# Moving the last early scale broadcast to another PSUM bank, starting the next unit's first transpose earlier, and reordering the hand-over from attention to the gate phase

A Trainium2 kernel in raw Bass, reviewed for correctness before it was run.

## The reference

~~~python
import numpy as np
import jax
import jax.numpy as jnp
def _softmax(x, axis=-1):
    return jax.nn.softmax(x, axis=axis)
def _gelu(x):
    return jax.nn.gelu(x, approximate=True)
def _silu(x):
    return jax.nn.silu(x)
def _sigmoid(x):
    return jax.nn.sigmoid(x)
def _layernorm(x, axis=-1, eps=1e-05):
    m = jnp.mean(x, axis=axis, keepdims=True)
    v = jnp.var(x, axis=axis, keepdims=True)
    return (x - m) / jnp.sqrt(v + eps)
def _scatter_add(tgt, idx, src, axis=0):
    return tgt.at[idx].add(src)
def _segment_sum(src, seg, n):
    return jax.ops.segment_sum(src, seg, n)
kernel_name = 'mk_flamingo_gated_d1_seqx_r4_b1c8b3'
def setup_inputs(seed: int=0):
    np.random.seed(seed)
    _w = jnp.asarray
    def _rec_inputs():
        import jax
        import jax.numpy as jnp
        _rk = jax.random.key(seed)
        x = 7.22e-05 + 1 * jax.random.normal(jax.random.fold_in(_rk, 1), (16, 128, 512), jnp.float32)
        _lenS = 128 - jax.random.randint(jax.random.fold_in(_rk, 7), (16,), 0, max(1, 128 // 4) + 1, jnp.int32)
        _lenS2 = 128 - jax.random.randint(jax.random.fold_in(_rk, 8), (16,), 0, max(1, 128 // 4) + 1, jnp.int32)
        _ctx_512P = jax.random.normal(jax.random.fold_in(_rk, 11), (16, 16, 128), jnp.float32)
        _ctx_512c = jax.random.dirichlet(jax.random.fold_in(_rk, 511), 0.3 * jnp.ones((16,), jnp.float32), (16, 128))
        _ctx_512t = jnp.einsum('bsk,bkd->bsd', _ctx_512c, _ctx_512P)
        _ctx_512t = _ctx_512t * jax.lax.rsqrt(jnp.mean(jnp.square(_ctx_512t)) + 1e-12) * 0.953939
        ctx_512 = -0.000514642 + 1.00011 * (_ctx_512t + 0.3 * jax.random.normal(jax.random.fold_in(_rk, 611), (16, 128, 128), jnp.float32))
        _g = jax.random.normal(jax.random.fold_in(_rk, 9001), (2, 1), jnp.float32)
        _g = jnp.sign(_g) * jnp.maximum(jnp.abs(_g), 1.0) + (_g == 0) * 1.0
        g_xattn = _g[0]
        g_ffn = _g[1]
        return (x, ctx_512, g_xattn, g_ffn)
    x, ctx_512, g_xattn, g_ffn = _rec_inputs()
    def _L0_xattn_setup():
        import jax, jax.numpy as jnp
        import numpy as np
        import math
        NUM_Q_HEADS = 32
        NUM_KV_HEADS = 8
        key = jax.random.key(seed)
        k1, k2, k3 = jax.random.split(key, 3)
        B, S, E = (2, 512, 512)
        kv_E = NUM_KV_HEADS * (E // NUM_Q_HEADS)
        q = jax.random.normal(k1, (B, S, E), dtype=jnp.float32)
        k = jax.random.normal(k2, (B, S, kv_E), dtype=jnp.float32)
        v = jax.random.normal(k3, (B, S, kv_E), dtype=jnp.float32)
        return {'q': q, 'k': k, 'v': v}
    _L0_xattn_all = _L0_xattn_setup()
    _L0_xattn_in = {k: v for k, v in _L0_xattn_all.items() if k in ()}
    del _L0_xattn_all
    def _L0_ffn_setup():
        import jax, jax.numpy as jnp
        import numpy as np
        EPS = 1e-05
        def fwht(x):
            orig_shape = x.shape
            n = orig_shape[-1]
            x = x.reshape(-1, n)
            h = 1
            while h < n:
                x = x.reshape(-1, n // (2 * h), 2, h)
                a, b = (x[:, :, 0, :], x[:, :, 1, :])
                x = jnp.stack([a + b, a - b], axis=2).reshape(-1, n)
                h *= 2
            return (x * (1.0 / np.sqrt(n))).reshape(orig_shape)
        def act_quant(x):
            scale = 127.0 / jnp.clip(jnp.max(jnp.abs(x), axis=-1, keepdims=True), EPS)
            q = jnp.clip(jnp.round(x * scale), -128.0, 127.0) / scale
            return x + jax.lax.stop_gradient(q - x)
        def weight_quant(w):
            scale = jnp.clip(jnp.mean(jnp.abs(w)), EPS)
            q = jnp.clip(jnp.round(w / scale), -1.0, 1.0) * scale
            return w + jax.lax.stop_gradient(q - w)
        def h_bitlinear(x, w):
            xq = act_quant(fwht(x))
            wq = weight_quant(w)
            return jnp.einsum('bsh,oh->bso', xq, wq)
        key = jax.random.key(seed)
        k1, k2, k3, k4 = jax.random.split(key, 4)
        H, I = (512, 2048)
        B, S = (2, 512)
        hidden_states = jax.random.normal(k1, (B, S, H), dtype=jnp.float32)
        w_gate = jax.random.normal(k2, (I, H), dtype=jnp.float32) * 0.02
        w_up = jax.random.normal(k3, (I, H), dtype=jnp.float32) * 0.02
        w_down = jax.random.normal(k4, (H, I), dtype=jnp.float32) * 0.02
        return {'hidden_states': hidden_states, 'w_gate': w_gate, 'w_up': w_up, 'w_down': w_down}
    _L0_ffn_all = _L0_ffn_setup()
    _L0_ffn_in = {k: v for k, v in _L0_ffn_all.items() if k in ('w_gate', 'w_up', 'w_down')}
    del _L0_ffn_all
    return {'x': x, 'ctx_512': ctx_512, 'g_xattn': g_xattn, 'g_ffn': g_ffn, 'L0_ffn_w_gate': _L0_ffn_in['w_gate'], 'L0_ffn_w_up': _L0_ffn_in['w_up'], 'L0_ffn_w_down': _L0_ffn_in['w_down']}
def reference(x, ctx_512, g_xattn, g_ffn, L0_ffn_w_gate, L0_ffn_w_up, L0_ffn_w_down):
    import jax
    import jax.numpy as jnp
    def _L0_xattn_ref(q, k, v):
        import jax, jax.numpy as jnp
        import numpy as np
        import math
        NUM_Q_HEADS = 32
        NUM_KV_HEADS = 8
        B, S, E = q.shape
        H, KV = (NUM_Q_HEADS, NUM_KV_HEADS)
        D = E // H
        G = H // KV
        scale = math.sqrt(D)
        qh = q.reshape(B, S, KV, G, D).transpose(0, 2, 3, 1, 4)
        kh = k.reshape(B, S, KV, D).transpose(0, 2, 1, 3)
        vh = v.reshape(B, S, KV, D).transpose(0, 2, 1, 3)
        scores = jnp.einsum('bkgsd,bktd->bkgst', qh, kh) / scale
        weights = jax.nn.softmax(scores, axis=-1)
        out = jnp.einsum('bkgst,bktd->bkgsd', weights, vh)
        return out.transpose(0, 3, 1, 2, 4).reshape(B, S, E)
    def _L0_ffn_ref(hidden_states, w_gate, w_up, w_down):
        import jax, jax.numpy as jnp
        import numpy as np
        EPS = 1e-05
        def fwht(x):
            orig_shape = x.shape
            n = orig_shape[-1]
            x = x.reshape(-1, n)
            h = 1
            while h < n:
                x = x.reshape(-1, n // (2 * h), 2, h)
                a, b = (x[:, :, 0, :], x[:, :, 1, :])
                x = jnp.stack([a + b, a - b], axis=2).reshape(-1, n)
                h *= 2
            return (x * (1.0 / np.sqrt(n))).reshape(orig_shape)
        def act_quant(x):
            scale = 127.0 / jnp.clip(jnp.max(jnp.abs(x), axis=-1, keepdims=True), EPS)
            q = jnp.clip(jnp.round(x * scale), -128.0, 127.0) / scale
            return x + jax.lax.stop_gradient(q - x)
        def weight_quant(w):
            scale = jnp.clip(jnp.mean(jnp.abs(w)), EPS)
            q = jnp.clip(jnp.round(w / scale), -1.0, 1.0) * scale
            return w + jax.lax.stop_gradient(q - w)
        def h_bitlinear(x, w):
            xq = act_quant(fwht(x))
            wq = weight_quant(w)
            return jnp.einsum('bsh,oh->bso', xq, wq)
        gate = h_bitlinear(hidden_states, w_gate)
        up = h_bitlinear(hidden_states, w_up)
        return h_bitlinear(jax.nn.silu(gate) * up, w_down)
    x = x + jnp.tanh(g_xattn[0]) * _L0_xattn_ref(_layernorm(x, axis=-1), ctx_512, ctx_512)
    x = x + jnp.tanh(g_ffn[0]) * _L0_ffn_ref(_layernorm(x, axis=-1), L0_ffn_w_gate, L0_ffn_w_up, L0_ffn_w_down)
    return x
_drawn_inputs = setup_inputs
def setup_inputs(seed=0):
    import zlib
    import numpy as np
    out = dict(_drawn_inputs(seed))
    spreads = {}
    factors = {}
    for name, (base, spread) in spreads.items():
        noise = np.random.default_rng([zlib.crc32(name.encode()), seed]).standard_normal(out[name].shape)
        drawn = base * np.exp(spread * noise) if base else spread * noise
        out[name] = jnp.asarray(drawn.astype(out[name].dtype))
    for name, factor in factors.items():
        out[name] = (out[name] * factor).astype(out[name].dtype)
    return out
~~~

## The kernel before

This version passed the check below.

Parts that the change does not touch are left out, as marked.

~~~python
from contextlib import ExitStack
import concourse.bass as bass
from concourse import mybir
F32 = mybir.dt.float32
F32R = mybir.dt.float32r
BF16 = mybir.dt.bfloat16
ALU = mybir.AluOpType
ACT = mybir.ActivationFunctionType
AX_X = mybir.AxisListType.X
P = 128
NB = 16
E = 512
NKV, G, D = 8, 4, 16
NH = NKV * G
HALF = NH // 2
ROWS = 2 * D
SLOT = 32
QUARTERS = 4
LEAD = 7
CHUNK = 4
I = 2048
NC = I // P
NJ = E // P
UB = 4
NU = NB // UB
UT = UB * P
T8 = P // NC
NG = UT // T8
NCH = 12
NGU = 8
GS = 3
CH = 2048
EPS = 1e-5
MAGIC = 12582912.0
C_E = float(E) ** -0.5
C_I = float(I) ** -0.5
QMAX = 127.0
# ... lines 38 to 54 left out
def flamingo_block(nc, x, k_t, v, w, gates, ident, had, had16, g_mask, g_mask_t, t_mask, out):
    with ExitStack() as ctx:
        def sb(name, shape, dt):
            return ctx.enter_context(nc.sbuf_tensor(name, shape, dt))
        sems = {}
        def sem(name):
            if name not in sems:
                sems[name] = ctx.enter_context(nc.semaphore(name))
            return sems[name]
        ps = ctx.enter_context(nc.psum_tensor("ps", [P, 8, 512], F32))
        x_all = sb("x_all", [P, NB, E], F32)
        wst = sb("wst", [P, 25600], F32)
        with nc.sbuf_tensor("reg", [P, 16384], F32) as reg:
            pass
        y_split = nc.sbuf_tensor("y_split", [P, 8, 512], F32R)
# ... lines 70 to 75 left out
        DOWN_AT = (14336, 15360, 0, 2048, 1024, 4096, 5120, 6144)
        RAW_AT = (0, 1, 2, 3, 4, 5, 6, 11, 12, 13, 14, 15, 7, 8, 9, 10)
# ... lines 78 to 110 left out
        X = wst[:, 12288:20480].rearrange("p (g c t) -> p g c t", g=NG, c=NC)
# ... lines 112 to 116 left out
        RING = 4
# ... lines 118 to 120 left out
        Z = reg_rest[:, 4096:12288].rearrange("p (g a) -> p g a", g=NG)
# ... lines 122 to 160 left out
        C_BANKS = 2
        M_BANK = ps[:, 6, 0:256].bitcast(BF16)
        LONE = QUARTERS * NB - 6
# ... lines 164 to 169 left out
        FIRST_TURN, FIRST_HAD, SECOND_TURN = (0, 3, 6, 9), (2, 5, 8, 11), (6, 9, 12, 15)
        INPUT_PEAK, INPUT_ROUND = {3: 0, 6: 1, 9: 2, 12: 3}, {4: 0, 7: 1, 10: 2, 13: 3}
        PEAKS = {5: 0, 8: 1, 11: 2}
        Y_BANKS, Z_BANKS = (4, 5, 3), (6, 7)
        LAST_DVE, LAST_ACT = (0, 2, 4, 6), (1, 3, 5, 7)
        AHEAD = 11
        KEPT_FILL = {14: (11, 16)}
        LAST_PEAKS = {5: 0, 7: 1, 9: 2, 11: 3, 13: 4, 14: 5}
        KEPT_OUT = {3: 1, 5: 2, 6: 3}
        DOWN_TO, KEPT_TO, LAST_TO = (7, 4, 5, 2), (0, 1, 2, 6), (7, 0, 1, 2)
        ABS_DVE = {b: (3 * b,) for b in range(5)}
        ABS_ACT = {**{b: (3 * b + 1, 3 * b + 2) for b in range(5)}, 5: (15,)}
        SHIFT = {7: (0, 1), 8: (2,), 9: (3, 4), 10: (5,), 11: (6, 7), 12: (8,), 13: (9, 10), 14: (11,), 15: (12, 13)}
        SIGN = {8: (0, 1), 9: (2,), 10: (3, 4), 11: (5,), 12: (6, 7), 13: (8,), 14: (9, 10), 15: (11,)}
        SIGN_LAST = {3: 21, 5: 22, 7: 23}
        SIGN_LATE = {2: 12, 3: 13, 5: 14, 6: 15}
        DOWN_ACT, DOWN_DVE = {0: 16, 1: 18, 4: 20, 5: 22}, {0: 17, 2: 19, 4: 21, 5: 23}
        EARLY_TURN = {7: 0, 9: 1, 11: 2, 13: 3}
        EARLY_HAD = {8: 0, 10: 1, 12: 2, 14: 3}
        EARLY_SECOND = {9: 0, 11: 1, 13: 2, 15: 3}
        MIDDLE = 6
        FIRST_DMA = 5
        SECOND_UNIT = {13: (0, 1), 15: (2, 3)}
        FRONTS = {5: 0, 7: 1, 9: 2, 11: 3}
        EARLY = range(7, 14)
        G_PLACE = 5
        ROUND_ACT = {9: 0, 11: 1}
        G_BANKS = (0, 2)
        U_BANKS = (1, 3, 6)
        T_BANK = ps[:, 7, :]
        O_BANK = ps[:, 6, :]
        def had_bank(b):
            return O_BANK if b in EARLY else T_BANK
        block = ctx.enter_context(nc.Block())
        def attention(step):
            for b in range(17):
                step(b)
        def exists(n):
            return 0 <= n < NB
        def m_count(n):
            return 16 * len(range(FIRST_DMA + (n - FIRST_DMA) % 2, n + 1, 2))
        def m_ready(eng, n):
            if n < FIRST_DMA:
                eng.wait_ge(sem("mt_done"), n + 1)
            else:
                eng.wait_ge(sem(f"m_in{n % 2}"), m_count(n))
        @block.sync
        def _(sp):
            def load_keys(c, heads=range(NKV)):
                for kv in heads:
                    i, a = kv % 4, kv // 4
                    sp.dma_start(kpad[c % 2][32 * i + D * a:32 * i + D * a + D, :, a, :],
                                 k_t.rearrange("(d k) (b t) -> k d b t", k=NKV, b=NB)[kv, :, CHUNK * c:CHUNK * c + CHUNK, :]
# ... lines 223 to 259 left out
            def turn_maxima(n):
                sp.wait_ge(sem("ms"), 5 * n + 5)
                sp.wait_ge(sem("cols_done"), QUARTERS * (n - 1))
                sp.dma_start_transpose(m_t[n % 2].rearrange("p (g q) -> p g q", g=G), m_parts).then_inc(sem(f"m_in{n % 2}"), 16)
            def more_keys(c):
                sp.wait_ge(sem("cols_done"), QUARTERS * CHUNK * (c - 1))
                load_keys(c)
                sp.wait_ge(sem("v_set"), c)
                load_values(c)
            more_keys(2)
            for b in range(FIRST_DMA - 1, NB):
                if b == 8:
                    more_keys(3)
                if b == 12:
                    sp.wait_ge(sem("cols_done"), 3 * CHUNK * QUARTERS)
                    sp.wait_ge(sem("pv_done"), 2 * 3 * CHUNK)
                    load_down(18)
# ... lines 277 to 279 left out
                if exists(b + 1):
                    turn_maxima(b + 1)
            sp.wait_ge(sem("cols_done"), NB * QUARTERS)
            sp.wait_ge(sem("v_set"), NB // CHUNK)
            sp.wait_ge(sem("tq_done"), NB)
# ... lines 285 to 315 left out
        def _(pool):
            pool.memset(ones_f[:, :], 1.0).then_inc(sem("ones_set"), 1)
            pool.memset(mhalf[:, :], -0.5).then_inc(sem("mhalf_set"), 1)
            pool.memset(m_magic[:, :], -MAGIC).then_inc(sem("mhalf_set"), 1)
# ... lines 320 to 362 left out
            def split_max(n):
                if not exists(n):
                    return
                pool.wait_ge(sem("max_done"), 2 * (QUARTERS * n + QUARTERS))
                if n > FIRST_DMA:
                    pool.wait_ge(sem(f"m_in{(n - 1) % 2}"), m_count(n - 1))
# ... lines 369 to 373 left out
                ones = ones_f[:, 0:NH].rearrange("p (g i a) -> p g i a", g=G, i=4)
                pool.tensor_tensor(part[0], nm, ones, ALU.mult).then_inc(step, 1)
                pool.wait_ge(step, base + 1)
                pool.tensor_tensor(m_rest, nm, part[0], ALU.subtract).then_inc(step, 1)
                pool.wait_ge(step, base + 2)
                pool.tensor_tensor(part[1], m_rest, ones, ALU.mult).then_inc(step, 1)
                pool.wait_ge(step, base + 3)
                pool.tensor_tensor(m_rest, m_rest, part[1], ALU.subtract).then_inc(step, 1)
                pool.wait_ge(step, base + 4)
                pool.tensor_tensor(part[2], m_rest, ones, ALU.mult).then_inc(step, 1)
            def add_attention(n, kvh):
                if not exists(n):
                    return
                pool.wait_ge(sem("fin_done"), 2 * n + kvh + 1)
                xv = x_all[:, n, :].rearrange("p (d h) -> p d h", d=D)[:, :, HALF * kvh:HALF * kvh + HALF]
                pool.tensor_tensor(xv, xv, att[kvh], ALU.add).then_inc(sem(f"x1_done{kvh}"), 1)
# ... lines 390 to 405 left out
            def early_scales(tb):
                pool.wait_ge(sem("f_c"), 4 * tb + 4)
                reach(pool, sem("f_t2"), tb)
                pool.tensor_scalar(diag[:, :], ident_f[:, :], f_max[:, 4:5], None, ALU.mult).then_inc(sem("f_dg"), 1)
                pool.tensor_scalar(m8_first[:, tb, :], t8m[:, :], f_max[:, 5:6], None, ALU.mult).then_inc(sem("f_dg"), 1)
            def butterflies(tb):
# ... lines 412 to 420 left out
                pool.tensor_tensor(x4[:, :, 1, :], b4[:, :, 0, :], b4[:, :, 1, :], ALU.subtract).then_inc(sem("f_b2"), 1)
            def step(b):
                split_max(b + 1)
                rsqrt_q(b + 4)
# ... lines 425 to 492 left out
        def _(pe):
# ... lines 494 to 539 left out
            def column_pair(b, j):
                c, a = QUARTERS * b + j, j // 2
                if c == LONE:
                    pe.wait_ge(sem("max_done"), 2 * QUARTERS * NB)
                for k in range(2):
                    pe.wait_ge(sem("exp_done"), c + k - (1 if c + k == LONE else 2))
                    for m, i in enumerate((2 * k, 2 * k + 1)):
                        pe.matmul(ps[:, column_bank(c + k) + m, :], kpad[b // CHUNK % 2][strip(i), b % CHUNK, a, :],
# ... lines 548 to 554 left out
            def weigh(n, kvh):
                if not exists(n):
                    return
                if kvh == 0 and n % CHUNK == 0:
                    pe.wait_ge(sem("v_set"), n // CHUNK + 1)
                pe.wait_ge(sem("exp_done"), QUARTERS * n + 2 * kvh + 2)
                reach(pe, sem("oev_done"), 2 * n + kvh)
                if kvh == 0 and n in EARLY_HAD and n in EARLY:
                    pe.wait_ge(sem("f_hc"), EARLY_HAD[n] + 1)
                if kvh == 0 and n in EARLY_TURN:
                    pe.wait_ge(sem("f_xt"), EARLY_TURN[n] + 1)
                if kvh == (1 if n in EARLY else 0) and exists(n + 3):
                    pe.wait_ge(sem("qt_done"), n + 4)
                if kvh == 1 and n + 1 < FIRST_DMA:
                    pe.wait_ge(sem("mt_done"), n + 2)
                if kvh == 1 and n == MIDDLE:
                    pe.wait_ge(sem("wsum_done"), 1)
                for l in range(4):
                    last = pe.matmul(O_BANK[SLOT * l:SLOT * l + SLOT, :], v_pad[n // CHUNK % 2][:, n % CHUNK, 4 * kvh + l, :],
                                     probs[:, 4 * kvh + l, :], start=True, stop=True, tile_position=(0, SLOT * l))
                last.then_inc(sem("pv_done"), 1)
            def turn_out(n, kvh):
                if not exists(n):
                    return
                pe.wait_ge(sem("oev_done"), 2 * n + kvh + 1)
                reach(pe, sem("fin_done"), 2 * n + kvh)
                if kvh == 0 and n + 1 in EARLY_HAD and n + 1 not in EARLY:
                    pe.wait_ge(sem("f_hc"), EARLY_HAD[n + 1] + 1)
                if kvh == 1 and n + 1 in EARLY_SECOND:
                    pe.wait_ge(sem("f_sg"), EARLY_SECOND[n + 1] + 1)
                for g in range(G):
                    last = pe.transpose(T_BANK[:, P * g:P * g + P], o_t[kvh][:, P * g:P * g + P], ident_f[:, :])
                last.then_inc(sem("to_done"), 1)
            def partial_sums():
                pe.wait_ge(sem("oev_done"), 2 * MIDDLE + 1)
                pe.wait_ge(sem("abs_act"), 11)
                pe.wait_ge(sem("abs_dve"), 5)
                pe.matmul(O_BANK[:, 256:256 + 2 * NGU], ones_f[:, :], part[:, 0:2 * NGU], start=True, stop=True
                          ).then_inc(sem("psum_done"), 1)
            def turn_max(n):
                if n == MIDDLE + 1:
                    partial_sums()
                if n >= FIRST_DMA:
                    return
                pe.wait_ge(sem("ms"), 5 * n + 5)
                if n == 0:
                    pe.wait_ge(sem("identb_set"), 1)
                if n > 0:
                    pe.wait_ge(sem("oev_done"), 2 * n - 1)
                else:
                    pe.wait_ge(sem("qt_done"), 3)
                for g in range(G):
                    last = pe.transpose(M_BANK[:, P * g:P * g + P], m_parts[:, P * g:P * g + P], ident_b[:, :])
                last.then_inc(sem("tm_done"), 1)
            def turn_queries(n):
# ... lines 610 to 613 left out
                else:
                    pe.wait_ge(sem("qn_done") if n < 4 else sem("qp_done"), n if n < 4 else n - 3)
                if n == 3:
                    pe.wait_ge(sem("mt_done"), 1)
# ... lines 618 to 621 left out
                elif n > 3:
                    pe.wait_ge(sem("oev_done"), 2 * (n - 3) + (1 if n - 3 in EARLY else 0))
                for j in range(NJ):
                    last = pe.transpose(O_BANK[:, P * j:P * j + P], q_norm[n % 2][:, P * j:P * j + P], ident_f[:, :])
                last.then_inc(sem("tq_done"), 1)
            def early_turn(b):
                tb = EARLY_TURN[b]
                pe.wait_ge(sem("f_b2"), 2 * tb + 2)
                pe.wait_ge(sem("oev_done"), 2 * b)
                for j in range(NJ):
                    last = pe.transpose(O_BANK[:, P * j:P * j + P], xn_first[tb][:, P * j:P * j + P], ident_f[:, :])
                last.then_inc(sem("f_t1"), 1)
            def early_had(b):
                tb = EARLY_HAD[b]
                if tb == 0:
                    pe.wait_ge(sem("const_in"), 16 * 5)
                pe.wait_ge(sem("f_xt"), tb + 1)
                if b in EARLY:
                    pe.wait_ge(sem("oev_done"), 2 * b)
                else:
                    pe.wait_ge(sem("fin_done"), 2 * b - 2)
                for j in range(NJ):
                    last = pe.matmul(had_bank(b)[:, P * j:P * j + P], xn_t[:, P * j:P * j + P], had_f[:, :], start=True, stop=True)
                last.then_inc(sem("f_h"), 1)
            def early_second(b):
                tb = EARLY_SECOND[b]
                pe.wait_ge(sem("f_dg"), 2 * tb + 2)
                pe.wait_ge(sem("fin_done"), 2 * b - 1)
                pe.matmul(T_BANK[:, 256:256 + P], ones_f[:, :], diag[:, :], start=True, stop=True).then_inc(sem("f_t2"), 1)
            def early_groups():
                pe.wait_ge(sem("f_dg"), 2 * UB)
                for tb in range(UB):
                    last = pe.matmul(ps[0:NG, G_PLACE, 0:T8], gm[:, (UB - 1 - tb) * (P // T8):(UB - 1 - tb) * (P // T8) + NG],
                                     m8_first[:, tb, :], start=(tb == 0), stop=(tb == UB - 1))
                last.then_inc(sem("gm_done"), 1)
            def last_steps():
                b = NB - 2
                quarter(b, 0)
                weigh(b - 1, 1)
                early_had(b)
                quarter(b, 1)
                turn_out(b - 1, 0)
                column_pair(b, 2)
                weigh(b, 0)
                turn_out(b - 1, 1)
                b = NB - 1
                column_pair(b, 0)
                weigh(b - 1, 1)
                turn_out(b - 1, 0)
                column_pair(b, 2)
                weigh(b, 0)
                early_second(b)
                turn_out(b - 1, 1)
            def step(b):
                quarter(b, 0)
                weigh(b - 1, 1)
# ... lines 678 to 694 left out
            def down_sum():
                pe.wait_ge(sem("fin_done"), 2 * NB)
                pe.wait_ge(sem("abs_act"), 11 + 4)
                pe.wait_ge(sem("abs_dve"), 5 + 4)
                pe.matmul(T_BANK[:, 0:8], ones_f[:, :], part[:, 2 * NGU:2 * NCH], start=True, stop=True).then_inc(sem("wsum_pe"), 1)
            def first_turn(n, tb):
                reach(pe, sem("f_b2"), n.times(2, 2))
                reach(pe, sem("f_xt"), n.times(1))
# ... lines 703 to 712 left out
            def second_turn(n, tb):
# ... lines 714 to 719 left out
                pe.matmul(ps[0:NG, 2, 384 + T8 * tb:384 + T8 * tb + T8], gm[:, (UB - 1 - tb) * (P // T8):(UB - 1 - tb) * (P // T8) + NG], m8u[:, :],
                          start=True, stop=True).then_inc(sem("f_t2"), 1)
            turn_queries(0)
            spin(3)
            quarter(-2, 1)
            quarter(-2, 2)
            quarter(-2, 3)
            quarter(-1, 0)
            turn_queries(1)
            spin(2)
            quarter(-1, 1)
            spin(1)
            quarter(-1, 2)
            spin(1)
            quarter(-1, 3)
            turn_queries(2)
            spin(2)
            turn_max(0)
            spin(4)
            for b in range(NB - 2):
                step(b)
            last_steps()
            def batch(u, tb):
                return Index(u.reg, UB * u.const + tb, UB)
            def quantise_input(u, step):
                for tb in range(UB):
                    if step == FIRST_TURN[tb]:
                        first_turn(batch(u, tb), tb)
                    if step == FIRST_HAD[tb]:
                        first_had(batch(u, tb))
                    if step == SECOND_TURN[tb]:
                        second_turn(batch(u, tb), tb)
            def rows(u, chain, ob, m, name, banks, used):
                n = len(banks)
                if ob >= n:
                    pe.wait_ge(sem(used), u.times(NC, ob + 1 - n))
                elif chain is not None and banks[ob] > 5:
                    pe.wait_ge(sem("z_out"), chain.times(16, 16))
                for j in range(NJ):
                    last = pe.matmul(ps[:, banks[ob % n], :], tern_gu[:, ob // 2, m, j, P * (ob % 2):P * (ob % 2) + P],
                                     q1_t[:, j, :], start=(j == 0), stop=(j == NJ - 1))
                last.then_inc(sem(name), 1)
            def gate_up(u, chain=None, first=False):
                for tb in range(UB):
                    reach(pe, sem(f"q1_in{tb}"), u.times(16, 16))
                for ob in range(NC):
                    if ob == 1:
                        reach(pe, sem("f_sg"), u.times(UB, UB))
# ... lines 768 to 772 left out
                    if first and ob == 2:
                        pe.wait_ge(sem("oev_done"), 2 * NB)
                        turn_out(NB - 1, 1)
                        pe.wait_ge(sem("exp_done"), QUARTERS * NB)
                        early_groups()
                    if first and ob == 8:
                        down_sum()
                    if first and ob % 2 == 0:
                        pe.wait_ge(sem("signed"), ob + 2)
                    if ob < NC - 1:
                        rows(u, chain, ob, 0, "g_done", G_BANKS, "gs_done")
                    if chain is not None and ob == 7:
                        chain_back(chain)
                    if ob == NC - 2:
                        rows(u, chain, NC - 1, 0, "g_done", G_BANKS, "gs_done")
                    rows(u, chain, ob, 1, "u_done", U_BANKS, "h_done")
                    if chain is not None and ob == 4:
                        reach_apart(pe, sem("ones_set"),
                                    (sem("mz_done"), chain.times(8, 8)),
                                    (sem("y_low"), chain.times(16, 16)))
                        pe.transpose(ps[0:NG, 4, 0:P], mz[:, :], ident_f[:, :]).then_inc(sem("c_t1"), 1)
            def chain_back(u):
                reach_apart(pe, sem("ones_set"), (sem("c_qs"), u.times(2, 2)))
                pe.transpose(ps[:, 5, 0:NG], diag[0:NG, :], ident_f[0:NG, 0:NG])
                for tb in range(UB):
                    last = pe.matmul(ps[:, 5, NG + T8 * tb:NG + T8 * tb + T8], gmt[:, tb, :], cz[:, 4, :],
                                     start=True, stop=True)
                last.then_inc(sem("c_t2"), 1)
            def transform(u, nxt):
                reach(pe, sem("h_done"), u.times(NC, NC))
                for s in range(18):
                    if s < 16:
                        if s > 2:
                            pe.wait_ge(sem("y_low"), u.times(16, s - 2))
                        for k in range(4):
                            last = pe.matmul(ps[:, Y_BANKS[s % 3], P * k:P * k + P],
                                             X[:, 4 * s + k, :, :].rearrange("p c t -> p (c t)"), had_f[:, :],
                                             start=True, stop=True)
                        last.then_inc(sem("a2_done"), 1)
                    if s > 1:
                        z = s - 2
                        reach(pe, sem("y_low"), u.times(16, z + 1))
                        if z > 1:
                            pe.wait_ge(sem("z_out"), u.times(16, z - 1))
                        elif z == 0:
                            pe.wait_ge(sem("had16_set"), 1)
                            pe.wait_ge(sem("su_kept"), u.times(1, 1))
                        pe.matmul(ps[:, Z_BANKS[z % 2], :], had16_r[:, :], y_high[z % RING],
                                  start=True, stop=False)
                        pe.matmul(ps[:, Z_BANKS[z % 2], :], had16_r[:, :], y_low[z % RING],
                                  start=False, stop=True).then_inc(sem("b2_done"), 1)
                        if nxt is None and z in KEPT_FILL:
                            project_kept(0, *KEPT_FILL[z])
# ... lines 826 to 847 left out
            def project_last(u):
                for tb in range(UB):
# ... lines 850 to 854 left out
                    product(LAST_TO[tb], tb, q2_last, 0, NC).then_inc(sem("d_done"), 1)
            pe.wait_ge(sem("exp_done"), QUARTERS * NB - 1)
            pe.wait_ge(sem("max_done"), 2 * QUARTERS * NB)
            gate_up(Index(None, 0), first=True)
            pe.wait_ge(sem("fin_done"), 2 * NB)
            pe.wait_ge(sem("f_su"), 1)
            with pe.Fori(0, NU - 2) as i:
# ... lines 862 to 866 left out
            gate_up(last_u, kept_u)
            pe.wait_ge(sem("gs_done"), last_u.times(NC, NC - 1))
            project_kept(0, 0, AHEAD)
            transform(last_u, None)
# ... lines 871 to 882 left out
        def _(act):
# ... lines 884 to 890 left out
            act.wait_ge(sem("ones_set"), 1)
            act.copy(q_b[:, 0:1], ones_f[:, 0:1]).then_inc(sem("woken"), 1)
            act.wait_ge(sem("ident_in"), 16)
            act.dma_start(x_all[:, 2:4, :], x[2:4].rearrange("b t e -> t b e")).then_inc(sem("x_in0"), 16)
            act.copy(ident_b[:, :], ident_f[:, :]).then_inc(sem("identb_set"), 1)
            def exp(n, j):
                if not exists(n):
# ... lines 898 to 902 left out
                act.activation(probs[:, 2 * j:2 * j + 2, :], ps[:, bank:bank + 2, :], ACT.Exp,
                               scale=D ** -0.5).then_inc(sem("exp_done"), 1)
            def copy_out(n, kvh):
                if not exists(n):
                    return
                act.wait_ge(sem("pv_done"), 2 * n + kvh + 1)
                reach(act, sem("to_done"), 2 * n + kvh - 1)
                act.copy(o_t[kvh], O_BANK).then_inc(sem("oev_done"), 1)
            def copy_max(n):
                if n >= FIRST_DMA:
                    return
                act.wait_ge(sem("tm_done"), n + 1)
                reach(act, sem("cols_done"), QUARTERS * (n - 1))
                act.copy(m_t[n % 2], M_BANK).then_inc(sem("mt_done"), 1)
            def copy_queries(n):
                if not exists(n):
                    return
                act.wait_ge(sem("tq_done"), n + 1)
                reach(act, sem("cols_done"), QUARTERS * (n - 3))
                act.copy(q_t[n % 4], O_BANK).then_inc(sem("qt_done"), 1)
            def absolute(h):
                loaded(act, h)
# ... lines 925 to 943 left out
            def round_had16():
                act.wait_ge(sem("const_in"), 16 * 5)
                act.copy(had16_r.rearrange("p (t c) -> p c t", c=NC), xn_t[:, 0:P].rearrange("p (c t) -> p c t", c=NC)).then_inc(sem("had16_set"), 1)
            def copy_had(b):
                tb = EARLY_HAD[b]
                act.wait_ge(sem("f_h"), tb + 1)
                reach(act, sem("f_qf"), tb)
                act.copy(had_out, had_bank(b)).then_inc(sem("f_hc"), 1)
            def step(b):
                exp(b, 0)
                copy_out(b - 1, 1)
# ... lines 955 to 963 left out
                halves = ABS_ACT.get(b, ())
                for h in halves[0:1]:
                    absolute(h)
                for h in SIGN.get(b, ())[0:1]:
                    sign(h)
                exp(b, 2)
                copy_out(b, 0)
                if b in EARLY_SECOND:
                    feed_second(EARLY_SECOND[b])
                exp(b, 3)
                if b in EARLY:
                    copy_queries(b + 3)
                copy_max(b + 1)
                for h in halves[1:]:
                    absolute(h)
                for h in SIGN.get(b, ())[1:]:
                    sign(h)
                if b == 6:
                    round_had16()
            def feed_second(tb):
                act.wait_ge(sem("f_t2"), tb + 1)
                act.copy(s_row[:, P * tb:P * tb + P], T_BANK[:, 256:256 + P]).then_inc(sem("f_sg"), 1)
            def feed_first(tb):
                act.wait_ge(sem("f_t1"), tb + 1)
                reach(act, sem("f_h"), tb)
                act.wait_ge(sem("had16_set"), 1)
                act.copy(xn_t, O_BANK).then_inc(sem("f_xt"), 1)
            act.wait_ge(sem("mhalf_set"), 3)
            copy_queries(0)
            act.wait_ge(sem("gates_in"), 16)
            act.activation(tg[:, :], graw[:, :], ACT.Tanh).then_inc(sem("tanh_done"), 1)
            normalise_q(1)
            copy_queries(1)
            normalise_q(2)
            copy_queries(2)
            copy_max(0)
            normalise_q(3)
            attention(step)
            def feed_first(n):
                reach(act, sem("f_t1"), n.times(1, 1))
                reach(act, sem("f_h"), n.times(1))
                act.copy(xn_t, ps[:, 0, :]).then_inc(sem("f_xt"), 1)
            def feed_second(n, tb):
                reach(act, sem("f_t2"), n.times(1, 1))
                act.copy(s_row[:, P * tb:P * tb + P], ps[:, 2, 256:256 + P]).then_inc(sem("f_sg"), 1)
            def apply(u, tb):
                n = batch(u, tb)
# ... lines 1011 to 1014 left out
            def silu(u, ob):
                reach(act, sem("gs_done"), u.times(NC, ob + 1))
                g = gs[ob % GS]
                act.activation(g, g, ACT.Silu).then_inc(sem("silu_done"), 1)
            def batch(u, tb):
                return Index(u.reg, UB * u.const + tb, UB)
            def input_pieces(u, s):
# ... lines 1022 to 1028 left out
            def rounding(u, p):
# ... lines 1030 to 1033 left out
                act.activation(q_z[:, 8 * p:8 * p + 8, :], z, ACT.Identity, bias=m_magic[:, :]).then_inc(sem("rounded_act"), 1)
            def evacuate(u, nxt):
                for s in range(18):
                    if s < 16:
# ... lines 1038 to 1040 left out
                        if s >= RING:
                            act.wait_ge(sem("b2_done"), u.times(16, s - RING + 1))
                        act.copy(y_high[s % RING], ps[:, Y_BANKS[s % 3], :]).then_inc(sem("y_out"), 1)
                    if s > 1:
                        z = s - 2
# ... lines 1046 to 1088 left out
        def _(dve):
# ... lines 1090 to 1129 left out
            def maximum(n, k):
# ... lines 1131 to 1136 left out
                for m in range(2):
                    dve.wait_ge(sem("rows_done"), 2 * r + m + 1)
                    dve.tensor_reduce(neg_max[n % 2][:, g:g + 2, i + m, :],
                                      ps[:, row_banks(r) + m, :].rearrange("p (g a t) -> p g a t", g=2, a=2),
                                      AX_X, ALU.max, negate=True).then_inc(sem("max_done"), 1)
            def finish(n, kvh):
                if not exists(n):
                    return
# ... lines 1145 to 1149 left out
                dve.scalar_tensor_tensor(att[kvh], t[:, 0:D, :], tg[:, 0:1], r_sum[:, kvh, :].unsqueeze(1).broadcast_to([P, D, HALF]),
                                         ALU.mult, ALU.mult).then_inc(sem("fin_done"), 1)
            def step(b):
                if b == MIDDLE + 1:
                    middle()
# ... lines 1155 to 1179 left out
            def early_peak(tb):
                dve.wait_ge(sem("f_hc"), tb + 1)
                dve.tensor_reduce(f_max[:, 0:1], had_out, AX_X, ALU.max, apply_absolute_value=True).then_inc(sem("f_c"), 1)
                dve.wait_ge(sem("f_c"), 4 * tb + 1)
                dve.tensor_scalar(f_max[:, 1:2], f_max[:, 0:1], 1.0 / QMAX, EPS / (QMAX * C_E), ALU.mult, ALU.max).then_inc(sem("f_c"), 1)
# ... lines 1185 to 1208 left out
            def down_scale():
                dve.wait_ge(sem("wsum_pe"), 1)
                dve.tensor_reduce(wsum[:, 2:3], T_BANK[:, 0:8], AX_X, ALU.add).then_inc(sem("wsum_done"), 1)
                dve.wait_ge(sem("wsum_done"), 2)
                dve.tensor_scalar(wsc[:, 2:3], wsum[:, 2:3], 1.0 / (E * I), EPS, ALU.mult, ALU.max).then_inc(sem("wsc_done"), 1)
# ... lines 1214 to 1217 left out
                dve.wait_ge(sem("wsd_done"), 1)
            def batch(u, tb):
                return Index(u.reg, UB * u.const + tb, UB)
            def front_statistics(u, tb):
# ... lines 1222 to 1241 left out
            def input_round(u, tb):
# ... lines 1243 to 1246 left out
                dve.tensor_scalar(q_b[:, :], q_int, MAGIC, None, ALU.subtract).then_inc(sem("f_qb"), 1)
                dve.tensor_scalar(diag[:, :], ident_f[:, :], f_max[:, 4:5], None, ALU.mult).then_inc(sem("f_dg"), 1)
                dve.tensor_scalar(m8u[:, :], t8m[:, :], f_max[:, 5:6], None, ALU.mult).then_inc(sem("f_dg"), 1)
            def input_scales(n):
# ... lines 1251 to 1254 left out
            def low(u, s):
                reach(dve, sem("y_out"), u.times(16, s + 1))
                dve.tensor_tensor(y_low[s % RING], ps[:, Y_BANKS[s % 3], :], y_high[s % RING].bitcast(F32), ALU.subtract
                                  ).then_inc(sem("y_low"), 1)
            def split_and_inputs(prev, u):
                for s in range(16):
                    low(prev, s)
# ... lines 1262 to 1270 left out
            def gate(u, ob):
                reach(dve, sem("g_done"), u.times(NC, ob + 1))
                reach(dve, sem("h_done"), u.times(NC, ob + 1 - GS))
                dve.tensor_tensor(gs[ob % GS], ps[:, G_BANKS[ob % 2], :], s_row, ALU.mult).then_inc(sem("gs_done"), 1)
            def hidden(u, ob):
                reach(dve, sem("silu_done"), u.times(NC, ob + 1))
# ... lines 1277 to 1285 left out
            def peak_of(u, g0, g1):
                reach(dve, sem("z_out"), u.times(16, g1 // 4))
                dve.tensor_reduce(mz[:, g0:g1], Z[:, g0:g1, :], AX_X, ALU.max,
                                  apply_absolute_value=True).then_inc(sem("mz_done"), 1)
            def chain(u):
                c = sem("c_step")
# ... lines 1292 to 1317 left out
                dve.wait_ge(sem("d_done"), u.times(UB, tb + 1))
                xv = x_all[:, u.times(UB, tb), :]
                dve.scalar_tensor_tensor(xv, ps[:, banks[tb], :], f_tok[:, tb:tb + 1], xv, ALU.mult, ALU.add
                                         ).then_inc(sem("out_done"), 1)
            statistics_q(0)
            first_queries()
            selectors()
            statistics_q(1)
            maximum(0, 0)
            statistics_q(2)
            maximum(0, 1)
            maximum(0, 2)
            maximum(0, 3)
            maximum(1, 0)
            maximum(1, 1)
            statistics_q(3)
            maximum(1, 2)
            for b in range(NB):
                step(b)
            def gates_and_chain(u, prev, more=False):
                reach(dve, sem("a2_done"), u.times(16))
                for ob in range(NC):
                    gate(u, ob)
                    if ob == 1 and prev is None:
                        dve.wait_ge(sem("signed"), 12)
                    if prev is not None and ob == 7:
                        chain_end(prev)
                    if ob > 0:
                        hidden(u, ob - 1)
                    if prev is None:
                        if ob in DOWN_DVE:
                            absolute(DOWN_DVE[ob])
                        if ob == 0:
                            finish(NB - 1, 0)
                        if ob == 1:
                            finish(NB - 1, 1)
                            dve.wait_ge(sem("gm_done"), 1)
                            dve.tensor_copy(su[:, 0, :], ps[0:NG, G_PLACE, 0:T8]).then_inc(sem("f_su"), 1)
                        if ob == 8:
                            down_scale()
                    else:
                        if ob < 3:
                            peak(prev, 5 + ob)
                        if ob == 5:
                            chain(prev)
                        if 12 <= ob < 14:
                            rounding(prev, ob - 10)
                        if more and ob >= 14:
                            rounding(prev, ob - 10)
                hidden(u, NC - 1)
            gates_and_chain(Index(None, 0), None)
            dve.wait_ge(sem("x1_done0"), NB)
            dve.wait_ge(sem("x1_done1"), NB)
            with dve.Fori(0, NU - 2) as i:
                keep_scales(Index(i, 0))
# ... lines 1373 to 1434 left out
def kernel(**inputs):
# ... lines 1436 to 1461 left out
    args = [nc.dram_tensor(n, a.shape, mybir.dt.from_np(a.dtype), kind="ExternalInput").ap()
            for n, a in arrays.items()]
    out = nc.dram_tensor("out", (NB, P, E), F32, kind="ExternalOutput").ap()
# ... lines 1465 to 1468 left out
~~~

## The change

The change shortens two stretches where engines wait on each other. The fourth early scale broadcast moves from the attention transpose bank to bank 3, which the score columns have released by then. This means `turn_out(14, 1)` no longer waits for ScalarE to copy it, and VectorE takes over the wait for the finished scale row. In each unit that has a next unit, the first transpose of the next unit's input is issued before the wait on the last hidden block, as soon as bank 0 is free. VectorE also finishes the first half of the last attention batch, `finish(NB - 1, 0)`, before its first absolute sum of down weights.

~~~diff
--- before.py
+++ after.py
@@ -197,8 +197,10 @@
         G_BANKS = (0, 2)
         U_BANKS = (1, 3, 6)
         T_BANK = ps[:, 7, :]
         O_BANK = ps[:, 6, :]
+        def second_bank(tb):
+            return T_BANK if tb < UB - 1 else ps[:, 3, :]
         def had_bank(b):
             return O_BANK if b in EARLY else T_BANK
         block = ctx.enter_context(nc.Block())
         def attention(step):
@@ -579,9 +581,9 @@
                 pe.wait_ge(sem("oev_done"), 2 * n + kvh + 1)
                 reach(pe, sem("fin_done"), 2 * n + kvh)
                 if kvh == 0 and n + 1 in EARLY_HAD and n + 1 not in EARLY:
                     pe.wait_ge(sem("f_hc"), EARLY_HAD[n + 1] + 1)
-                if kvh == 1 and n + 1 in EARLY_SECOND:
+                if kvh == 1 and n + 1 in EARLY_SECOND and n + 1 < NB - 1:
                     pe.wait_ge(sem("f_sg"), EARLY_SECOND[n + 1] + 1)
                 for g in range(G):
                     last = pe.transpose(T_BANK[:, P * g:P * g + P], o_t[kvh][:, P * g:P * g + P], ident_f[:, :])
                 last.then_inc(sem("to_done"), 1)
@@ -645,10 +647,13 @@
                 last.then_inc(sem("f_h"), 1)
             def early_second(b):
                 tb = EARLY_SECOND[b]
                 pe.wait_ge(sem("f_dg"), 2 * tb + 2)
-                pe.wait_ge(sem("fin_done"), 2 * b - 1)
-                pe.matmul(T_BANK[:, 256:256 + P], ones_f[:, :], diag[:, :], start=True, stop=True).then_inc(sem("f_t2"), 1)
+                if b < NB - 1:
+                    pe.wait_ge(sem("fin_done"), 2 * b - 1)
+                else:
+                    pe.wait_ge(sem("exp_done"), QUARTERS * NB - 2)
+                pe.matmul(second_bank(tb)[:, 256:256 + P], ones_f[:, :], diag[:, :], start=True, stop=True).then_inc(sem("f_t2"), 1)
             def early_groups():
                 pe.wait_ge(sem("f_dg"), 2 * UB)
                 for tb in range(UB):
                     last = pe.matmul(ps[0:NG, G_PLACE, 0:T8], gm[:, (UB - 1 - tb) * (P // T8):(UB - 1 - tb) * (P // T8) + NG],
@@ -742,9 +747,9 @@
             def batch(u, tb):
                 return Index(u.reg, UB * u.const + tb, UB)
             def quantise_input(u, step):
                 for tb in range(UB):
-                    if step == FIRST_TURN[tb]:
+                    if tb > 0 and step == FIRST_TURN[tb]:
                         first_turn(batch(u, tb), tb)
                     if step == FIRST_HAD[tb]:
                         first_had(batch(u, tb))
                     if step == SECOND_TURN[tb]:
@@ -798,8 +803,11 @@
                     last = pe.matmul(ps[:, 5, NG + T8 * tb:NG + T8 * tb + T8], gmt[:, tb, :], cz[:, 4, :],
                                      start=True, stop=True)
                 last.then_inc(sem("c_t2"), 1)
             def transform(u, nxt):
+                if nxt is not None:
+                    reach(pe, sem("gs_done"), u.times(NC, NC - 1))
+                    first_turn(batch(nxt, 0), 0)
                 reach(pe, sem("h_done"), u.times(NC, NC))
                 for s in range(18):
                     if s < 16:
                         if s > 2:
@@ -981,9 +989,9 @@
                 if b == 6:
                     round_had16()
             def feed_second(tb):
                 act.wait_ge(sem("f_t2"), tb + 1)
-                act.copy(s_row[:, P * tb:P * tb + P], T_BANK[:, 256:256 + P]).then_inc(sem("f_sg"), 1)
+                act.copy(s_row[:, P * tb:P * tb + P], second_bank(tb)[:, 256:256 + P]).then_inc(sem("f_sg"), 1)
             def feed_first(tb):
                 act.wait_ge(sem("f_t1"), tb + 1)
                 reach(act, sem("f_h"), tb)
                 act.wait_ge(sem("had16_set"), 1)
@@ -1335,8 +1343,10 @@
             for b in range(NB):
                 step(b)
             def gates_and_chain(u, prev, more=False):
                 reach(dve, sem("a2_done"), u.times(16))
+                if prev is None:
+                    dve.wait_ge(sem("f_sg"), UB)
                 for ob in range(NC):
                     gate(u, ob)
                     if ob == 1 and prev is None:
                         dve.wait_ge(sem("signed"), 12)
@@ -1344,12 +1354,12 @@
                         chain_end(prev)
                     if ob > 0:
                         hidden(u, ob - 1)
                     if prev is None:
+                        if ob == 0:
+                            finish(NB - 1, 0)
                         if ob in DOWN_DVE:
                             absolute(DOWN_DVE[ob])
-                        if ob == 0:
-                            finish(NB - 1, 0)
                         if ob == 1:
                             finish(NB - 1, 1)
                             dve.wait_ge(sem("gm_done"), 1)
                             dve.tensor_copy(su[:, 0, :], ps[0:NG, G_PLACE, 0:T8]).then_inc(sem("f_su"), 1)
~~~

## The check

The check is the build for the chip, then a run in the instruction-level simulator with its race detector on. The run must end, and the outputs must be finite and agree with the reference within bounds. The ways it can end:

A. it passes
B. a data race: two accesses to the same memory (SBUF, PSUM or DRAM) that nothing orders, a PSUM bank conflict among them
C. a semaphore race: a wait that different increments can meet, or an increment or clear that is not ordered with a wait and can change what the wait sees
D. deadlock or hang: instructions wait on each other for ever, whether the build finds the cycle, the simulator stops, or the run times out
E. NaN or inf turns up in an output or on the way
F. wrong values: finite, but they differ from the reference by more than the check allows
G. a read of memory that was never written or still holds another tile's data, or an access out of bounds
H. the build refuses the kernel: no space, an operand or instruction that the hardware rules do not allow, or a check of the builder such as low-precision accumulation
I. the chip stops the program with an error

## The review, before the run

**Bank 3 for the last broadcast.** `early_second(15)` has tb = 3, so PE writes `ps[:, 3, 256:384]`. `feed_second(3)` reads through the same `second_bank(tb)`, so the two sides agree.

The earlier owner of bank 3 is a score column. `column_bank` is not shown, but the waits fix most of it:
- In `column_pair`, column 58 waits for 57 exps, so it takes column 56's pair. Column 59 takes the row pair once all maxima are done, and column 60 takes column 57's pair.
- The rotation has three pairs, so 61 shares with 58, 62 with 59 and 63 with 60.
- The first `gate_up` uses banks 0 and 1 after 63 exps and writes bank 5 only after 64. Column 63 is therefore likely in banks 4 and 5.
- `C_BANKS = 2` suggests columns start at bank 2, which puts 61 in banks 2–3 and 62 in 0–1.

On that reading, `QUARTERS * NB - 2` = 62 covers exp 61, the last reader of bank 3. If 61 and 62 were swapped, this would be a race.

The next writer is the up block `ob == 1` (`U_BANKS[1]` = 3). PE passes `reach(pe, sem("f_sg"), u.times(UB, UB))` = 4 first, so ScalarE's read is over.

**Dropped waits.** `turn_out(14, 1)` writes bank 7, which no longer holds this broadcast. It still waits for `fin_done` 29, the read of `turn_out(14, 0)`. For tb 0 to 2 both old waits remain.

**The scale row.** VectorE's `gate` reads all of `s_row`. The old order ran through PE's `f_sg` wait in `turn_out(14, 1)`. The new `dve.wait_ge(sem("f_sg"), UB)` replaces it for unit 0. Later units keep their old order.

**Can that wait hang?** `f_sg` 4 needs `f_t2` 4. That needs `f_dg` 8 and 62 exps, and `weigh(15, 0)` has already waited for 62. ScalarE reaches `feed_second(3)` after `copy_out(15, 0)`, which needs `to_done` 29; `turn_out(14, 0)` precedes it on PE. Before the change, `gate(0, 0)` already depended on `f_sg` 4 through PE, so no new cycle appears.

**`finish(15, 0)` before `absolute(17)`.** `finish` needs `turn_out(15, 0)`. `turn_out(15, 1)` at `ob == 2` follows it and needs its result, so it belongs before that point. The visible wait on the later `abs_dve` total is `down_sum` at `ob == 8`, for 9. VectorE has issued all four down halves by `ob == 5`.

**Hoisted first transpose.** ScalarE copies this result from `ps[:, 0, :]`, so the transpose lands in bank 0. Even gate blocks use bank 0, the last being 14. `gs_done` at 16u + 15 says `gate(u, 14)` has read it, and block 15 is in bank 2. From unit 1 on, the earlier ScalarE reader is covered by `reach(pe, sem("f_xt"), n.times(1))`; in unit 0, PE has waited for 63 exps before the first `gate_up`. The page "PSUM — Partial Sum Buffer" asks for ordering by bank and quadrant; this meets it.

Counts hold. `tb > 0` removes the old call, and the new one runs once in every transform with a next unit. `first_had` still follows `h_done`, so bank 1 is protected from the read of up block 15.

**Least trusted place.** PE now waits on `f_b2` for the next unit's first batch before issuing any `a2` matmul. If ScalarE or GpSimd produced that batch only after the first Y copy, this would deadlock. The old schedule transposed it at step 0, and `SECOND_UNIT` appears to prepare unit 1 during attention. That points to fronts made a unit ahead, independent of `a2`. The producing code is left out, so this is inference.

**Numerics, shapes, uninitialised reads.** The operands and the `start=True, stop=True` group are unchanged. The 128 columns read are exactly those written.

Chances: A 82%, B 7%, C 1%, D 6%, E 0.5%, F 1%, G 1%, H 1%, I 0.5%.

Forecast: A

## The result

The version passed the check. It also gave the right result on a Trainium2 chip.

## An earlier try

An earlier version of this change failed with a data race:

~~~text
RaceCondition: Single-core race (core 0)
READ(wst) without proper synchronization with prior op WRITE(wst) which is Activation instruction #163, but this READ is only synchronized with Activation instructions through #161.
Prior Instruction I-4209 : ACT TensorCopy wait:S[f_t2]>=4 out=[dt.float32@wst_set+25472:[[25600, 128], [1, 128]]] in=[dt.float32@ps_set+1792:[[4096, 128], [1, 128]]]  update:S[f_sg]++1
Current Instruction I-5494 : DVE TensorTensor wait:S[g_done]>=1 out=[dt.float32@wst_set+21504:[[25600, 128], [1, 512]]] in=[dt.float32@ps_set:[[4096, 128], [1, 512]], dt.float32@wst_set+25088:[[25600, 128], [1, 512]]] op=AluOpType.mult  update:S[gs_done]++1
~~~

From that version to this one:

~~~diff
--- before.py
+++ after.py
@@ -1338,18 +1338,20 @@
             maximum(0, 3)
             maximum(1, 0)
             maximum(1, 1)
             statistics_q(3)
             maximum(1, 2)
             for b in range(NB):
                 step(b)
             def gates_and_chain(u, prev, more=False):
                 reach(dve, sem("a2_done"), u.times(16))
+                if prev is None:
+                    dve.wait_ge(sem("f_sg"), UB)
                 for ob in range(NC):
                     gate(u, ob)
                     if ob == 1 and prev is None:
                         dve.wait_ge(sem("signed"), 12)
                     if prev is not None and ob == 7:
                         chain_end(prev)
                     if ob > 0:
                         hidden(u, ob - 1)
                     if prev is None:
~~~

## Which parts matter

Each of these was run through the same check:

- the change without its part at lines 649 to 746 (from `pe.wait_ge(sem("fin_done"), 2 * b - 1)`) of the kernel before: failed with a data race ("PsumBankConflict: PSUM bank conflict (core 0): Activation READ(ps) and the earlier PE WRITE(ps) both use PSUM bank 0, partitions 0-31, and nothing orders them: the earlier instruction is PE instruction #1062 and engine Activation is only synchronized with PE instructions through #1058. Two engines may not access one 2048-byte PSUM bank within the same 32-partition quadrant at the same time, reads included and whether or not their bytes overlap (here partitions 0-127 on PE and 0-127 on Activation): the bank is one single-ported RAM per partition and the h")
- the change without its part at lines 985 to 985 (from `act.copy(s_row[:, P * tb:P * tb + P], T_BANK[:, 256:256 + P]).then_inc`) of the kernel before: failed with a data race ("PsumBankConflict: PSUM bank conflict (core 0): Activation READ(ps) and the earlier PE WRITE(ps) both use PSUM bank 7, partitions 0-31, and nothing orders them: the earlier instruction is PE instruction #905 and engine Activation is only synchronized with PE instructions through #901. Two engines may not access one 2048-byte PSUM bank within the same 32-partition quadrant at the same time, reads included and whether or not their bytes overlap (here partitions 0-127 on PE and 0-127 on Activation): the bank is one single-ported RAM per partition and the har")
- the change without its part at lines 1339 to 1351 (from `for ob in range(NC):`) of the kernel before: failed with a data race ("RaceCondition: Single-core race (core 0) / READ(wst) without proper synchronization with prior op WRITE(wst) which is Activation instruction #163, but this READ is only synchronized with Activation instructions through #161. / Prior Instruction I-4209 : ACT TensorCopy wait:S[f_t2]>=4 out=[dt.float32@wst_set+25472:[[25600, 128], [1, 128]]] in=[dt.float32@ps_set+1792:[[4096, 128], [1, 128]]]  update:S[f_sg]++1")

## Why

**The scale row.** `gate` multiplies by all 512 columns of `s_row`, and ScalarE writes that row in four pieces of 128.

In the kernel before, `turn_out(14, 1)` made PE wait for `f_sg` 4. Every gate product came later in PE order, so VectorE inherited that wait through `g_done`. The change removes the PE wait for batch 15. PE's next `f_sg` wait is `reach(pe, sem("f_sg"), u.times(UB, UB))` at `ob == 1`, after gate block 0 has been issued.

The new `dve.wait_ge(sem("f_sg"), UB)` closes the hole. The earlier try lacked it and raced. The write was ScalarE's copy at `wst_set+25472`, which is the fourth piece, 384 columns past the row's start at 25088. The read was VectorE's product waiting on `S[g_done]>=1`, which is block 0 of unit 0.

The try and the fixed version differ in that wait alone. The run without the part at lines 1339 to 1351 reports the same race.

**Both ends of the moved broadcast.** PE writes `second_bank(tb)[:, 256:256 + P]` and ScalarE copies from the same expression. In the earlier try the copy reads `ps_set+1792`, which is 3 × 512 + 256, so it really is bank 3.

With only the ScalarE line put back, the run failed on bank 7, with PE instructions #905 and #901. In `last_steps`, `early_second(b)` is one matmul, followed directly by the four transposes of `turn_out(b - 1, 1)`. The gap of four fits those transposes overwriting bank 7 while ScalarE reads it. The wait that used to hold them back is gone, so for bank 7 the bank move is what makes removing it legal.

**Bank 3 before and after.** The broadcast waits for `exp_done` 62. `weigh(15, 0)`, earlier in PE order, also waits for 62, so the explicit wait restates an order PE already has. The next writer of bank 3 is up block 1, issued after PE's `f_sg` 4.

Which score column used bank 3 last depends on a function left out. The pass shows that the order is enough, not how tight it is. A broadcast issued before the last read of that bank would break it (not run).

**The hoisted transpose.** ScalarE reads this result from `ps[:, 0, :]`. Before writing there, PE waits for `gs_done` at 16u + 15. That is VectorE's read of gate block 14, the last even block and so the last in bank 0. Block 15 uses bank 2. A wait one lower would not cover that read (not run).

The old call is switched off by `tb > 0`. The run without the part at lines 649 to 746 kept both calls and failed on bank 0: PE instruction #1062 against a synchronisation through #1058. A repeated set of four transposes, written after ScalarE's wait was already met, fits this. The body of `first_turn` is left out, so this is a fit and not a proof. That run also undid PE's half of the broadcast's bank move and its wait, while ScalarE still read bank 3, so it says nothing separate about them.

**Progress.** PE now waits for the next unit's first batch before the `a2` matmuls. The run ended, so no cycle exists, although most of the code that produces the batch is left out.

**Not settled.** No run isolates moving `finish(NB - 1, 0)` ahead of `absolute`. The kernel before passed with the other order. No run isolates the `exp_done` wait either.

## On a chip

A simulator pass leaves open the chip's real timing; the Trainium skill's page "PSUM — Partial Sum Buffer" says that engines meeting on one bank and quadrant raise an error and mostly read wrong data, even near the edge of the overlap without the error. Here the version also gave the right result on a Trainium2 chip, which covers the timings of that run only.

## The review in hindsight

The forecast was right. The deciding step was the one on the scale row: "The old order ran through PE's `f_sg` wait in `turn_out(14, 1)`. The new `dve.wait_ge(sem("f_sg"), UB)` replaces it for unit 0." The earlier try shows that exactly this replacement separates a race from a pass. The review also noted that `weigh(15, 0)` had already waited for 62.

The account of bank 3 leaned on a guess, that `C_BANKS = 2` means columns start at bank 2. It was marked as a reading, and the column rotation is left out, so the lines shown do not settle it. That same point about `weigh(15, 0)` was used only against a hang. It also shows that the new `exp_done` wait adds no order PE lacked, which the review did not say.

The place named as least trusted, the possible deadlock on `f_b2`, turned out sound. The review said openly that it was inferred.

## What to carry to other kernels

When a wait is removed from one engine, list every reader and writer on other engines that inherited its order through a later semaphore, and give each one the wait directly if it loses it. Here a PE wait that guarded a PSUM bank was also the only thing ordering VectorE's first read of an SBUF row. When a buffer moves to another bank, change writer and reader together, and when a call is hoisted, switch off the old call. Runs that left out the reader's move, or the part that switches off the old call, each failed with a bank conflict.
